# A change to a kernel

A Trainium2 kernel in raw Bass. Each change is traced through the code before it is run; then its result is given, and at the end why.

## The inputs

From the reference program:

~~~python
kernel_name = 'mk_adaln_d1_jaxref_r8_27b5dc'
~~~

The reference program's inputs, by name, type and shape:

~~~text
L0_attn_x: float32 [2, 2048, 256]
L0_attn_Wq: float32 [256, 256]
L0_attn_bq: float32 [256]
L0_attn_Wk: float32 [256, 256]
L0_attn_bk: float32 [256]
L0_attn_Wv: float32 [256, 256]
L0_attn_bv: float32 [256]
L0_attn_Wg: float32 [256, 256]
L0_attn_bg: float32 [256]
L0_attn_Wo: float32 [256, 256]
L0_attn_bo: float32 [256]
L0_ffn_W_up: float32 [1024, 256]
L0_ffn_W_gate: float32 [1024, 256]
L0_ffn_W_down: float32 [256, 1024]
L0_c: float32 [2, 256]
L0_wmod: float32 [256, 1536]
~~~

## The kernel

This version passes the check below. Parts that the changes do not touch are left out, as marked.

~~~python
import numpy as np
import concourse.bass as bass
from concourse import mybir
from contextlib import ExitStack
F32 = mybir.dt.float32
F16 = mybir.dt.float16
ALU = mybir.AluOpType
ACT = mybir.ActivationFunctionType
P = 128
B, T, D = 2, 2048, 256
H = 16
DK = D // H
CS = 64
E = 1024
DC = D // P
EC = E // P
TILES = 2
GT = TILES * P
# ... lines 19 to 24 stand in the diff
LN_EPS = 1e-5
Q_EPS = 1e-8
DEN_EPS = 1e-6
S_N = 2.0 ** 5
S_W = 2.0 ** 10
S_O = 2.0 ** 4
S_H = 2.0 ** -7
S_QKVG = S_N * S_W
S_Y = S_O * S_W
def constants():
# ... lines 35 to 42 left out
    rope *= np.float32(1.0 / S_QKVG)
    rope = rope.reshape(T // GT, TILES, P, 2 * DK).transpose(0, 2, 1, 3).copy()
    head = np.arange(P) // DK
    mask = np.concatenate([head[:, None] == head[None, :], head[:, None] == np.arange(HH)[None, :]], 1)
# ... lines 47 to 53 stand in the diff
            return ctx.enter_context(nc.sbuf_tensor(name, shape, dt))
        def sem(name):
            return ctx.enter_context(nc.semaphore(name))
        ident = sb("ident", [P, P])
        mask = sb("mask", [P, 2, VW])
# ... lines 59 to 65 stand in the diff
        wf32 = sb("wf32", [P, 3, DC * E])
        ba = sb("ba", [1, 4 * D])
        bo_rows = sb("bo_rows", [P, D])
# ... lines 69 to 79 stand in the diff
        wa_lo = sb("wa_lo", [P, B, DC, 4 * D], F16)
        wo_hi = sb("wo_hi", [P, B, DC, D], F16)
        wo_lo = sb("wo_lo", [P, B, DC, D], F16)
        bias_a = sb("bias_a", [P, 4 * D], F16)
# ... lines 84 to 90 stand in the diff
        prod3 = sb("prod3", [P, 2])
        below = sb("below", [P, DC * E], F16)
        w3 = sb("w3", [P, 3, DC * E], F16)
        w_up3 = w3[:, 0, :].rearrange("p (c e) -> p c e", c=DC)
        w_gate3 = w3[:, 1, :].rearrange("p (c e) -> p c e", c=DC)
        w_down3 = w3[:, 2, :].rearrange("p (e d) -> p e d", e=EC)
# ... lines 97 to 117 left out
        gated = sb("gated", [P, TILES, D])
# ... lines 119 to 125 left out
        h2_lo = sb("h2_lo", [P, DC, GT], F16)
        hid = sb("hid", [P, PAIRS, 2, GT])
        hid_hi = sb("hid_hi", [P, 2, EC, GT], F16)
# ... lines 129 to 137 stand in the diff
        ps_tr = bank[4][:, :].rearrange("p (c t) -> p c t", c=DC)
        ps_qk = bank[5]
        ps_vg = bank[6]
        ps_kv = bank[7][:, 0:2 * VW].rearrange("p (h v) -> p h v", h=2)
# ... lines 142 to 156 stand in the diff
        bo_scl, bo_hi_made, bo_lo_made = sem("bo_scl"), sem("bo_hi_made"), sem("bo_lo_made")
        abs_made, abs_added, scale_sum, scale_made, thr_made = [
            sem(n) for n in ("abs_made", "abs_added", "scale_sum", "scale_made", "thr_made")]
        below_made, ternary_made, gb_made = sem("below_made"), sem("ternary_made"), sem("gb_made")
        const_made = sem("const_made")
        picks_zeroed, picks_made = sem("picks_zeroed"), sem("picks_made")
        ln_stats = [sem(f"ln{i}_stats") for i in (1, 2)]
        ln_mv = [sem(f"ln{i}_mean_var") for i in (1, 2)]
        ln_var = [sem(f"ln{i}_var_scaled") for i in (1, 2)]
        ln_rstd = [sem(f"ln{i}_rstd") for i in (1, 2)]
        ln_done = [sem(f"ln{i}_normalised") for i in (1, 2)]
        n1_turned, n1_hi_made, n1_lo_made = sem("n1_turned"), sem("n1_hi_made"), sem("n1_lo_made")
        qk_projected, vg_projected = sem("qk_projected"), sem("vg_projected")
        rope_multiplied, rope_added, neg_made, exp_made, qk_made = [
            sem(n) for n in ("rope_multiplied", "rope_added", "neg_made", "exp_made", "qk_made")]
        v_copied, gate_made = sem("v_copied"), sem("gate_made")
        q_turned, q_copied = sem("q_turned"), sem("q_copied")
        kv_summed, kv_masked, state_made = sem("kv_summed"), sem("kv_masked"), sem("state_made")
        num_made, den_made, rden_made, num_gated, o_made = [
            sem(n) for n in ("num_made", "den_made", "rden_made", "num_gated", "o_made")]
        o_turned, o_hi_made, o_lo_made = sem("o_turned"), sem("o_hi_made"), sem("o_lo_made")
        y_made, x1_made = sem("y_made"), sem("x1_made")
        n2_turned, h2_made, h2_hi_made, h2_lo_made = [sem(n) for n in ("n2_turned", "h2_made", "h2_hi_made", "h2_lo_made")]
        up_made, gate_up_made, tanh_made, hid_part, hid_made, hid_hi_made, hid_lo_made = [
            sem(n) for n in ("up_made", "gate_up_made", "tanh_made", "hid_part", "hid_made", "hid_hi_made", "hid_lo_made")]
        y2_made, y2_gated, out_made = sem("y2_made"), sem("y2_gated"), sem("out_made")
# ... lines 183 to 185 left out
        def need(eng, semaphore, value):
            if not isinstance(value, int) or value > 0:
                eng.wait_ge(semaphore, value)
        def on(i, g):
# ... lines 190 to 200 stand in the diff
            for t in range(GROUPS - 1, GROUPS + 3):
                step(0, t)
        @block.sync
        def _(sp):
            def load_x(i, g):
                need(sp, ln_done[0], TILES * upto(i, g - 2))
                sp.dma_start(x_in[:, g % 2], x_v[g % 2, i + g // 2]).then_inc(x_loaded[g % 2], 16)
            def load_rope(i, g):
# ... lines 209 to 228 stand in the diff
                if on(i, k + 1) and k >= 0:
                    load_rope(i, k + 1)
                if on(i, k):
                    need(sp, x1_made, upto(i, k - 2))
                    sp.dma_start(x_res[:, k % 2], x_v[k % 2, i + k // 2]).then_inc(xr_loaded[k % 2], 16)
                if on(i, k - 3):
                    d = k - 3
                    sp.wait_ge(out_made, upto(i, d))
                    sp.dma_start(out_v[d % 2, i + d // 2], out_sb[:, d % 2]).then_inc(stored[d % 2], 16)
            steps(sp, step)
            for p in range(2):
                sp.wait_ge(stored[p], 16 * (GROUPS // 2))
        @block.gpsimd
        def _(pool):
            nc.gpsimd.memset(ones[:], 1.0).then_inc(const_made, 1)
            nc.gpsimd.memset(mean_mat[:], 1.0 / (D * E)).then_inc(const_made, 1)
            nc.gpsimd.memset(minus_half[:], -0.5).then_inc(const_made, 1)
            nc.gpsimd.memset(pick_a[:], 0.0).then_inc(picks_zeroed, 1)
            nc.gpsimd.memset(pick_o[:], 0.0).then_inc(picks_zeroed, 1)
            nc.gpsimd.memset(state[:, :, CH - 1], 0.0).then_inc(const_made, 1)
            nc.gpsimd.memset(v_ext[:, :, :, :, P:VW], 1.0).then_inc(const_made, 1)
            pool.wait_ge(picks_zeroed, 2)
# ... lines 251 to 258 stand in the diff
            pool.wait_ge(picks_made, n)
            def inverse_std(i, g, which):
                pool.wait_ge(ln_var[which], upto(i, g))
                nc.gpsimd.tensor_tensor(rstd[:, which], var_s[:, which], minus_half[:], ALU.pow)\
                  .then_inc(ln_rstd[which], 1)
            def step(i, k):
# ... lines 265 to 269 left out
                def add_rope(s):
                    pool.wait_ge(rope_multiplied, TILES * (upto(i, pr) - 1) + s + 1)
                    nc.gpsimd.tensor_tensor(rot[:, s], rot[:, s], neg[:, s], ALU.add).then_inc(rope_added, 1)
# ... lines 273 to 296 left out
                if on(i, dn):
                    pool.wait_ge(y2_gated, upto(i, dn))
                    need(pool, stored[dn % 2], 16 * (i + dn // 2))
                    nc.gpsimd.tensor_tensor(out_sb[:, dn % 2], y2g[:], x1[:, dn % 2], ALU.add).then_inc(out_made, 1)
# ... lines 301 to 306 left out
                    split_hidden(ff, 2)
                if on(i, at):
                    inverse_std(i, at, 1)
# ... lines 310 to 341 stand in the diff
                    act.wait_ge(neg_made, TILES * (upto(i, pr) - 1) + s + 1)
                    nc.scalar.activation(neg[:, s], neg[:, s], ACT.Exp).then_inc(exp_made, 1)
                def values_and_gate(s):
                    n = TILES * (upto(i, pr) - 1) + s + 1
                    act.wait_ge(vg_projected, n)
                    nc.scalar.activation(v_ext[:, pr % 2, s, :, 0:P],
                                         ps_vg[:, 0:D].rearrange("p (h v) -> p h v", h=2), ACT.Copy,
                                         scale=S_O / S_QKVG).then_inc(v_copied, 1)
                    nc.scalar.activation(gate_t[:, pr % 2, s], ps_vg[:, D:2 * D], ACT.Tanh,
                                         scale=0.5 / S_QKVG).then_inc(gate_made, 1)
# ... lines 352 to 357 left out
                def hidden_high(f, p):
                    act.wait_ge(hid_made, PAIRS * (upto(i, f) - 1) + p + 1)
                    nc.scalar.activation(hid_hi[:, f % 2, 2 * p:2 * p + 2], hid[:, p], ACT.Copy)\
                      .then_inc(hid_hi_made, 1)
                if on(i, at):
                    act.wait_ge(q_turned, upto(i, at))
                    nc.scalar.activation(q_t[:], ps_tr, ACT.Copy).then_inc(q_copied, 1)
                if on(i, dn):
# ... lines 366 to 371 stand in the diff
                        nc.scalar.activation(h2[:, c], ps_tr[:, c], ACT.Identity,
                                             scale=cb_scale[:, c, ff % 2:ff % 2 + 1],
                                             bias=sb_shift[:, c, ff % 2:ff % 2 + 1]).then_inc(h2_made, 1)
                    act.wait_ge(h2_made, DC * upto(i, ff))
                    nc.scalar.activation(h2_hi[:], h2[:], ACT.Copy).then_inc(h2_hi_made, 1)
                if on(i, pr):
                    keys_exp(1)
                if on(i, ff):
# ... lines 380 to 385 stand in the diff
                if on(i, at):
                    act.wait_ge(o_turned, upto(i, at))
                    nc.scalar.activation(o_hi[:], ps_tr, ACT.Copy).then_inc(o_hi_made, 1)
                if on(i, ff):
# ... lines 390 to 469 stand in the diff
                    nc.vector.tensor_scalar(thr[:, 0], scale3[:], 0.5, None, ALU.mult).then_inc(thr_made, 1)
                    nc.vector.tensor_scalar(thr[:, 1], scale3[:], -0.5, None, ALU.mult).then_inc(thr_made, 1)
                    nc.vector.tensor_scalar(tanh_scale[:], scale3[:, 0:1], 0.5 / S_N, None, ALU.mult).then_inc(thr_made, 1)
                    nc.vector.tensor_tensor(prod3[:, 0:1], scale3[:, 0:1], scale3[:, 1:2], ALU.mult).then_inc(thr_made, 1)
# ... lines 474 to 487 stand in the diff
            def mean_var(i, g, which):
                for s in range(TILES):
                    nc.vector.bn_aggr(mv[:, which, s], stats[:, which, s]).then_inc(ln_mv[which], 1)
                dve.wait_ge(ln_mv[which], TILES * upto(i, g))
                nc.vector.tensor_scalar(var_s[:, which], mv[:, which, :, 1], LN_EPS, S_N ** -2, ALU.add, ALU.mult)\
                  .then_inc(ln_var[which], 1)
            def normalise(i, g, which, src, dst):
                dve.wait_ge(ln_rstd[which], upto(i, g))
                for s in range(TILES):
                    nc.vector.tensor_scalar(dst[:, s], src[:, s], mv[:, which, s, 0:1], rstd[:, which, s:s + 1],
                                            ALU.subtract, ALU.mult).then_inc(ln_done[which], 1)
            def step(i, k):
# ... lines 500 to 532 left out
                def gate_num(s):
                    n = TILES * (upto(i, at) - 1) + s + 1
                    dve.wait_ge(num_made, n)
                    nc.vector.tensor_scalar(den[:, s].rearrange("p (h e) -> p h e", h=2), ps_num[s][:, :, P:VW],
                                            DEN_EPS, None, ALU.add).then_inc(den_made, 1)
# ... lines 538 to 545 left out
                    mask_state(0)
                if on(i, ff):
# ... lines 548 to 553 stand in the diff
                    negative(0)
                if on(i, at):
# ... lines 556 to 561 left out
                    dve.wait_ge(ln_stats[0], TILES * upto(i, nxt))
                if on(i, at):
# ... lines 564 to 569 stand in the diff
                    dve.wait_ge(h2_hi_made, upto(i, ff))
                    nc.vector.tensor_tensor(h2_lo[:], h2[:], h2_hi[:], ALU.subtract).then_inc(h2_lo_made, 1)
                if on(i, dn):
                    dve.wait_ge(y2_made, upto(i, dn))
                    need(dve, out_made, upto(i, dn) - 1)
                    nc.vector.tensor_tensor(y2g[:], ps_y2, gb_scaled[:, dn % 2:dn % 2 + 1].broadcast_to([P, TILES, D]),
                                            ALU.mult).then_inc(y2_gated, 1)
# ... lines 577 to 579 left out
                    negative(1)
                if on(i, at):
# ... lines 582 to 587 stand in the diff
                    elu_one(1)
                if on(i, ff):
                    silu_gate(ff, 1)
                if on(i, at):
                    dve.wait_ge(o_hi_made, upto(i, at))
                    nc.vector.tensor_tensor(o_lo[:], ps_tr, o_hi[:], ALU.subtract).then_inc(o_lo_made, 1)
                if on(i, ff):
                    silu_gate(ff, 2)
                if on(i, at):
                    dve.wait_ge(y_made, upto(i, at))
                    dve.wait_ge(xr_loaded[at % 2], 16 * (i + at // 2 + 1))
                    need(dve, out_made, upto(i, at) - 2)
                    nc.vector.scalar_tensor_tensor(x1[:, at % 2], ps_y, 1.0 / S_Y, x_res[:, at % 2], ALU.mult, ALU.add)\
                      .then_inc(x1_made, 1)
                    dve.wait_ge(x1_made, upto(i, at))
                    tile_stats(i, at, 1, x1[:, at % 2])
                    dve.wait_ge(ln_stats[1], TILES * upto(i, at))
# ... lines 605 to 653 stand in the diff
                        last = nc.tensor.transpose(ps_tr[:, c, s * P:(s + 1) * P], src[:, s, c * P:(c + 1) * P], ident[:])
# ... lines 655 to 666 stand in the diff
                        need(pe, x1_made, upto(i, pr - 2))
# ... lines 668 to 680 stand in the diff
                        need(pe, num_gated, TILES * (upto(i, at) - 1) - 1)
                        pe.wait_ge(v_copied, TILES * upto(i, at))
                    else:
                        pe.wait_ge(kv_masked, CH * (upto(i, at) - 1) + c)
                    for h in range(2):
                        last = nc.tensor.matmul(ps_kv[:, h], qk[r, at % 2, s, D + h * P:D + (h + 1) * P],
                                                v_ext[r, at % 2, s, h], start=c == 0 and h == 0, stop=c == CH - 1,
                                                skip_group_check=True)
                    last.then_inc(kv_summed, 1)
                def numerator(s):
# ... lines 691 to 696 left out
                    for c in (2 * s, 2 * s + 1):
                        r = CS * (c % 2)
                        for h in range(2):
                            last = nc.tensor.matmul(ps_num[s][r:r + CS, h], q_t[:, h, c * CS:(c + 1) * CS],
                                                    state[:, at % 2, c, h], start=True, stop=True)
                    last.then_inc(num_made, 1)
                def up_gate(p):
# ... lines 704 to 707 left out
                    for dst, w, sig in ((ps_up[p % 2], w_up3, up_made), (ps_gate[p % 2], w_gate3, gate_up_made)):
                        for e in range(2):
                            ee = slice((2 * p + e) * P, (2 * p + e + 1) * P)
                            for c in range(DC):
                                nc.tensor.matmul(dst[:, e], w[:, c, ee], h2_hi[:, c], start=c == 0, stop=False)
                                last = nc.tensor.matmul(dst[:, e], w[:, c, ee], h2_lo[:, c], start=False, stop=c == DC - 1)
                        last.then_inc(sig, 1)
                def down(s):
# ... lines 716 to 719 left out
                    for e in range(EC):
# ... lines 721 to 723 left out
                        last = nc.tensor.matmul(ps_y2[:, s], hid_lo[:, dn % 2, e, toks], w_down3[:, e],
                                                start=False, stop=e == EC - 1)
                    if s == TILES - 1:
                        last.then_inc(y2_made, 1)
                if on(i, at):
                    pe.wait_ge(qk_made, TILES * upto(i, at))
                    need(pe, n1_lo_made, upto(i, pr))
                    turn(qk[:, at % 2]).then_inc(q_turned, 1)
# ... lines 732 to 737 stand in the diff
                    down(0)
                if on(i, at):
# ... lines 740 to 744 left out
                if on(i, ff):
                    pe.wait_ge(ln_done[1], TILES * upto(i, ff))
                    need(pe, q_copied, upto(i, at))
                    turn(n2).then_inc(n2_turned, 1)
                if on(i, dn):
                    down(1)
# ... lines 751 to 760 stand in the diff
                    pe.wait_ge(o_made, TILES * upto(i, at))
                    need(pe, h2_made, DC * upto(i, ff))
                    turn(o).then_inc(o_turned, 1)
                if on(i, pr):
# ... lines 765 to 770 stand in the diff
                    for s in range(TILES):
                        toks = slice(s * P, (s + 1) * P)
# ... lines 773 to 776 left out
                        last = nc.tensor.matmul(ps_y[:, s], pick_o[:, at % 2], bias_o[:], start=False, stop=True)
                    last.then_inc(y_made, 1)
                if on(i, nxt):
# ... lines 780 to 788 stand in the diff
    a = {k.replace("L0_", ""): np.asarray(v) for k, v in inputs.items()}
    rope, mask, ident = constants()
    arrays = {
        "x": a["attn_x"],
        "w_attn": np.concatenate([a[f"attn_W{n}"].T for n in "qkvg"], 1),
        "w_out": a["attn_Wo"].T,
        "b_attn": np.concatenate([a[f"attn_b{n}"] for n in "qkvg"])[None],
        "b_out": a["attn_bo"][None],
        "w_up": a["ffn_W_up"].T,
        "w_gate": a["ffn_W_gate"].T,
        "w_down": a["ffn_W_down"].T,
        "c_t": a["c"].T,
        "w_mod": a["wmod"],
# ... lines 802 to 807 stand in the diff
    args = [nc.dram_tensor(f"in_{k}", v.shape, F32, kind="ExternalInput").ap() for k, v in arrays.items()]
    out = nc.dram_tensor("block_out", (B, T, D), F32, kind="ExternalOutput").ap()
# ... lines 810 to 812 left out
~~~

## The check

Each version is built for the chip and then run in the instruction-level simulator with its race detector on. The run must end, and the outputs must be finite and agree with the reference within bounds. A version can fail by a data race, a semaphore race, a deadlock, NaN or inf, wrong values, a read of memory that it has not written, or a refusal by the build. The simulator fills memory that was never written with NaN and refuses most reads of bytes that still belong to an earlier tile.

## Change 1, to the kernel above

~~~diff
--- before.py
+++ after.py
@@ -19,6 +19,7 @@
 CH = GT // CS
 GROUPS = B * T // GT
 FIRST = 5
+ABS_CUTS = 2
 PAIRS = EC // 2
 HH = P // DK
 VW = P + HH
@@ -47,7 +48,7 @@
     mask = np.stack([mask] * 2, 1).astype(np.float32)
     return rope, mask, np.eye(P, dtype=np.float32)
 def block_kernel(nc, x, w_attn, w_out, b_attn, b_out, w_up, w_gate, w_down, c_t, w_mod,
-                 rope_t, mask_t, ident_t, out):
+                 rope_t, mask_t, ident_t, batch_t, out):
     ctx = ExitStack()
     with ctx:
         def sb(name, shape, dt=F32):
@@ -59,7 +60,7 @@
         c_sb = sb("c_sb", [P, DC, B])
         c_th = sb("c_th", [P, DC, B])
         silu_c = sb("silu_c", [P, DC, B])
-        silu_rows = sb("silu_rows", [P, DC, B, P])
+        batch_rows = sb("batch_rows", [B, B, P])
         wmod = sb("wmod", [P, DC, 6 * D])
         wa32 = sb("wa32", [P, DC, 4 * D])
         wo32 = sb("wo32", [P, DC, D])
@@ -69,11 +70,13 @@
         ones = sb("ones", [1, P])
         mean_mat = sb("mean_mat", [P, P])
         shift = sb("shift", [P, DC, B, 4])
-        sa_rows = sb("sa_rows", [P, DC, P])
+        sa_rows = sb("sa_rows", [P, DC, 2, B, 32])
         ca_scale = sb("ca_scale", [P, DC, B])
         cb_scale = sb("cb_scale", [P, DC, B])
         sb_shift = sb("sb_shift", [P, DC, B])
-        gates = sb("gates", [P, B, 2, D])
+        gates = sb("gates", [B, 2 * D])
+        gate_sign = sb("gate_sign", [B, 2 * D])
+        gate_abs = sb("gate_abs", [B, 2 * D])
         gb_scaled = sb("gb_scaled", [P, B, D])
         bo_scaled = sb("bo_scaled", [P, D])
         wa_hi = sb("wa_hi", [P, B, DC, 4 * D], F16)
@@ -84,7 +87,7 @@
         bias_o = sb("bias_o", [P, D], F16)
         pick_a = sb("pick_a", [P, B, P], F16)
         pick_o = sb("pick_o", [P, B, P], F16)
-        abs_sums = sb("abs_sums", [P, 3, 4])
+        abs_sums = sb("abs_sums", [P, 3, ABS_CUTS])
         scale3 = sb("scale3", [P, 3])
         thr = sb("thr", [P, 2, 3])
         tanh_scale = sb("tanh_scale", [P, 1])
@@ -129,9 +132,8 @@
         hid_lo = sb("hid_lo", [P, 2, EC, GT], F16)
         y2g = sb("y2g", [P, TILES, D])
         out_sb = sb("out_sb", [P, 2, TILES, D])
-        gate_sign, gate_abs = hid[:, 0:B], hid[:, B:2 * B]
         wo_scaled = x1[:, 0]
-        abs_junk = gated[:].rearrange("p s d -> p (s d)")
+        abs_junk = hid[:, 0:2].rearrange("p a b c -> p (a b c)")
         bank = [ctx.enter_context(nc.psum_tensor(f"bank{i}", [P, 512], F32)) for i in range(8)]
         ps_up = [bank[0][:, :].rearrange("p (e t) -> p e t", e=2), bank[2][:, :].rearrange("p (e t) -> p e t", e=2)]
         ps_gate = [bank[1][:, :].rearrange("p (e t) -> p e t", e=2), bank[3][:, :].rearrange("p (e t) -> p e t", e=2)]
@@ -142,15 +144,20 @@
         ps_num = [bank[7][:, 0:2 * VW].rearrange("p (h v) -> p h v", h=2),
                   bank[5][:, 0:2 * VW].rearrange("p (h v) -> p h v", h=2)]
         ps_y = bank[5][:, :].rearrange("p (s d) -> p s d", s=TILES)
+        ps_mod = bank[7][:, 0:4 * DC * B].rearrange("p (c b n) -> p c b n", c=DC, b=B)
+        ps_gates = [bank[2], bank[3]]
         ps_y2 = bank[6][:, :].rearrange("p (s d) -> p s d", s=TILES)
-        s_small, s_wmod, s_wa, s_wo, s_wf = [sem(f"{n}_loaded") for n in ("small", "wmod", "w_attn", "w_out", "w_ffn")]
+        s_c, s_ident, s_ba, s_mask, s_batch, s_wmod_a, s_wmod_b, s_wa, s_wo = [
+            sem(f"{n}_loaded") for n in ("c", "ident", "b_attn", "mask", "batch_rows", "wmod_a", "wmod_b", "w_attn", "w_out")]
+        s_wf = [sem(f"w_ffn{m}_loaded") for m in range(3)]
         x_loaded = [sem(f"x_loaded{i}") for i in range(2)]
         xr_loaded = [sem(f"xr_loaded{i}") for i in range(2)]
         rope_loaded = [sem(f"rope_loaded{i}") for i in range(2)]
         stored = [sem(f"stored{i}") for i in range(2)]
-        c_tanh, silu_made, silu_rows_made = sem("c_tanh"), sem("silu_made"), sem("silu_rows_made")
-        mod_cols, mod_rows, shift_made, sa_made = sem("mod_cols"), sem("mod_rows"), sem("shift_made"), sem("sa_made")
-        scales_made, gates_part, gates_made = sem("scales_made"), sem("gates_part"), sem("gates_made")
+        c_tanh, silu_made = sem("c_tanh"), sem("silu_made")
+        mod_cols, gate_rows, shift_made, sa_made = sem("mod_cols"), sem("gate_rows"), sem("shift_made"), sem("sa_made")
+        ca_made, second_made, gates_spread = sem("ca_made"), sem("second_made"), sem("gates_spread")
+        gates_part, gates_made = sem("gates_part"), sem("gates_made")
         bias_sum, bias_hi, bias_lo = sem("bias_sum"), sem("bias_hi"), sem("bias_lo")
         wa_hi_made, wa_lo_made, wo_scl, wo_hi_made, wo_lo_made = [
             sem(n) for n in ("wa_hi_made", "wa_lo_made", "wo_scl", "wo_hi_made", "wo_lo_made")]
@@ -190,11 +197,9 @@
             return not isinstance(i, int) or 0 <= g < GROUPS
         def upto(i, g):
             return 2 * i + g + 1 if not isinstance(i, int) else max(0, min(g + 1, GROUPS))
-        def steps(eng, step, between=None):
+        def steps(eng, step):
             for t in range(-1, FIRST):
                 step(0, t)
-                if between:
-                    between(t)
             with eng.Fori(0, (GROUPS - 1 - FIRST) // 2) as i:
                 step(i, FIRST)
                 step(i, FIRST + 1)
@@ -209,20 +214,23 @@
                 need(sp, rope_multiplied, TILES * upto(i, g - 2))
                 sp.dma_start(rope[:, g % 2], rope_t[i + g // 2].rearrange("p (s c) -> p s c", s=TILES))\
                   .then_inc(rope_loaded[g % 2], 16)
-            sp.dma_start(c_sb[:], c_t.rearrange("(k p) b -> p k b", p=P)).then_inc(s_small, 16)
-            sp.dma_start(ident[:], ident_t).then_inc(s_small, 16)
-            sp.dma_start(ba[:], b_attn).then_inc(s_small, 16)
-            sp.dma_start(mask[:], mask_t).then_inc(s_small, 16)
-            sp.dma_start(wmod[:], w_mod.rearrange("(k p) n -> p k n", p=P)).then_inc(s_wmod, 16)
+            sp.dma_start(c_sb[:], c_t.rearrange("(k p) b -> p k b", p=P)).then_inc(s_c, 16)
             load_x(0, 0)
+            wmod_v = w_mod.rearrange("(k p) n -> p k n", p=P)
+            sp.dma_start(wmod[:, :, 0:2 * D], wmod_v[:, :, 0:2 * D]).then_inc(s_wmod_a, 16)
+            sp.dma_start(ident[:], ident_t).then_inc(s_ident, 16)
             sp.dma_start(wa32[:], w_attn.rearrange("(c p) n -> p c n", p=P)).then_inc(s_wa, 16)
+            sp.dma_start(ba[:], b_attn).then_inc(s_ba, 16)
             load_rope(0, 0)
+            sp.dma_start(wmod[:, :, 2 * D:6 * D], wmod_v[:, :, 2 * D:6 * D]).then_inc(s_wmod_b, 16)
             load_x(0, 1)
+            sp.dma_start(mask[:], mask_t).then_inc(s_mask, 16)
+            sp.dma_start(batch_rows[:], batch_t).then_inc(s_batch, 16)
             sp.dma_start(wo32[:], w_out.rearrange("(c p) n -> p c n", p=P)).then_inc(s_wo, 16)
             sp.dma_start(bo_rows[:], b_out.broadcast_to([P, D])).then_inc(s_wo, 16)
-            sp.dma_start(wf32[:, 0].rearrange("p (c e) -> p c e", c=DC), w_up.rearrange("(c p) e -> p c e", p=P)).then_inc(s_wf, 16)
-            sp.dma_start(wf32[:, 1].rearrange("p (c e) -> p c e", c=DC), w_gate.rearrange("(c p) e -> p c e", p=P)).then_inc(s_wf, 16)
-            sp.dma_start(wf32[:, 2].rearrange("p (e d) -> p e d", e=EC), w_down.rearrange("(e p) d -> p e d", p=P)).then_inc(s_wf, 16)
+            sp.dma_start(wf32[:, 0].rearrange("p (c e) -> p c e", c=DC), w_up.rearrange("(c p) e -> p c e", p=P)).then_inc(s_wf[0], 16)
+            sp.dma_start(wf32[:, 1].rearrange("p (c e) -> p c e", c=DC), w_gate.rearrange("(c p) e -> p c e", p=P)).then_inc(s_wf[1], 16)
+            sp.dma_start(wf32[:, 2].rearrange("p (e d) -> p e d", e=EC), w_down.rearrange("(e p) d -> p e d", p=P)).then_inc(s_wf[2], 16)
             def step(i, k):
                 if on(i, k + 1) and k >= 1:
                     load_x(i, k + 1)
@@ -251,8 +259,8 @@
             pool.wait_ge(const_made, 5)
             n = 0
             for b in range(B):
-                for row in (64 * b, 64 * b + 32):
-                    for pick, value in ((pick_a, S_N), (pick_o, S_O)):
+                for pick, value, rows in ((pick_a, S_N, (32 * b, 64 + 32 * b)), (pick_o, S_O, (64 * b, 64 * b + 32))):
+                    for row in rows:
                         need(pool, picks_made, n)
                         nc.gpsimd.memset(pick[row:row + 1, b, :], value).then_inc(picks_made, 1)
                         n += 1
@@ -310,32 +318,40 @@
             steps(pool, step)
         @block.scalar
         def _(act):
-            act.wait_ge(s_small, 4 * 16)
+            act.wait_ge(s_c, 16)
             nc.scalar.activation(c_th[:], c_sb[:], ACT.Tanh, scale=0.5).then_inc(c_tanh, 1)
-            act.wait_ge(scales_made, 1)
-            act.wait_ge(s_wa, 16)
-            for b in range(B):
-                for c in range(DC):
-                    nc.scalar.activation(wa_hi[:, b, c], wa32[:, c], ACT.Copy, scale=ca_scale[:, c, b:b + 1])\
-                      .then_inc(wa_hi_made, 1)
-            act.wait_ge(bias_sum, 2)
-            for half in range(2):
-                nc.scalar.activation(bias_a[:, 512 * half:512 * (half + 1)], bank[half][:], ACT.Copy, scale=S_W)\
-                  .then_inc(bias_hi, 1)
-            def setup(t):
-                if t == -1:
+            def sum_abs(m):
+                act.wait_ge(s_wf[m], 16)
+                width = DC * E // ABS_CUTS
+                for q in range(ABS_CUTS):
+                    need(act, abs_made, ABS_CUTS * m + q)
+                    nc.scalar.activation(abs_junk[:, 0:width], wf32[:, m, width * q:width * (q + 1)], ACT.Abs,
+                                         accum_out=abs_sums[:, m, q:q + 1]).then_inc(abs_made, 1)
+            def setup(place):
+                if place == "norm turned":
+                    act.wait_ge(ca_made, 1)
+                    act.wait_ge(s_wa, 16)
+                    for c in range(DC):
+                        nc.scalar.activation(wa_hi[:, 0, c], wa32[:, c], ACT.Copy, scale=ca_scale[:, c, 0:1])\
+                          .then_inc(wa_hi_made, 1)
+                    for half in range(2):
+                        act.wait_ge(bias_sum, half + 1)
+                        nc.scalar.activation(bias_a[:, 512 * half:512 * (half + 1)], bank[half][:], ACT.Copy, scale=S_W)\
+                          .then_inc(bias_hi, 1)
+                    for c in range(DC):
+                        nc.scalar.activation(wa_hi[:, 1, c], wa32[:, c], ACT.Copy, scale=ca_scale[:, c, 1:2])\
+                          .then_inc(wa_hi_made, 1)
+                if place == "first exp":
+                    sum_abs(0)
+                if place == "first values":
                     for b in range(B):
                         act.wait_ge(wo_scl, b + 1)
                         nc.scalar.activation(wo_hi[:, b], wo_scaled, ACT.Copy).then_inc(wo_hi_made, 1)
                     act.wait_ge(bo_scl, 2)
                     nc.scalar.activation(bias_o[:], bo_scaled[:], ACT.Copy).then_inc(bo_hi_made, 1)
-                    act.wait_ge(s_wf, 3 * 16)
-                    for m in range(3):
-                        for q in range(4):
-                            n = 4 * m + q
-                            need(act, abs_made, n)
-                            nc.scalar.activation(abs_junk, wf32[:, m, 512 * q:512 * (q + 1)], ACT.Abs,
-                                                 accum_out=abs_sums[:, m, q:q + 1]).then_inc(abs_made, 1)
+                if place == "second values":
+                    sum_abs(1)
+                    sum_abs(2)
             def step(i, k):
                 nxt, pr, at, ff, dn = k + 1, k, k - 1, k - 2, k - 3
                 def keys_exp(s):
@@ -366,6 +382,8 @@
                     hidden_high(dn, PAIRS - 1)
                 if on(i, pr):
                     keys_exp(0)
+                if k == 0:
+                    setup("first exp")
                 if on(i, ff):
                     act.wait_ge(n2_turned, upto(i, ff))
                     for c in range(DC):
@@ -380,6 +398,8 @@
                     tanh_up(0)
                 if on(i, pr):
                     values_and_gate(0)
+                if k == 0:
+                    setup("first values")
                 if on(i, ff):
                     hidden_high(ff, 0)
                     tanh_up(1)
@@ -390,80 +410,88 @@
                     hidden_high(ff, 1)
                 if on(i, pr):
                     values_and_gate(1)
+                if k == 0:
+                    setup("second values")
                 if on(i, ff):
                     tanh_up(2)
                     hidden_high(ff, 2)
                 if on(i, nxt):
                     act.wait_ge(n1_turned, upto(i, nxt))
                     nc.scalar.activation(n1_hi[:], ps_tr, ACT.Copy).then_inc(n1_hi_made, 1)
+                if k == -1:
+                    setup("norm turned")
                 if on(i, ff):
                     tanh_up(3)
-            steps(act, step, setup)
+            steps(act, step)
         @block.vector
         def _(dve):
             dve.wait_ge(c_tanh, 1)
             nc.vector.scalar_tensor_tensor(silu_c[:], c_th[:], 1.0, c_sb[:], ALU.add, ALU.mult).then_inc(silu_made, 1)
-            dve.wait_ge(silu_made, 1)
-            nc.vector.tensor_scalar(silu_rows[:].rearrange("p c b n -> p (c b) n"),
-                                    silu_c[:].rearrange("p c b -> p (c b)").unsqueeze(2).broadcast_to([P, DC * B, P]),
-                                    0.5, None, ALU.mult).then_inc(silu_rows_made, 1)
-            dve.wait_ge(mod_cols, 1)
-            nc.vector.tensor_scalar(shift[:], bank[4][:, 0:DC * B * 4].rearrange("p (c b n) -> p c b n", c=DC, b=B),
-                                    0.5, None, ALU.mult).then_inc(shift_made, 1)
-            dve.wait_ge(shift_made, 1)
-            nc.vector.tensor_scalar(ca_scale[:], shift[:, :, :, 1], 1.0, S_W, ALU.add, ALU.mult).then_inc(scales_made, 1)
-            nc.vector.tensor_scalar(cb_scale[:], shift[:, :, :, 3], 1.0, None, ALU.add).then_inc(scales_made, 1)
-            nc.vector.tensor_scalar(sb_shift[:], shift[:, :, :, 2], S_N, None, ALU.mult).then_inc(scales_made, 1)
-            for b in range(B):
-                nc.vector.tensor_copy(sa_rows[:, :, 64 * b:64 * (b + 1)],
-                                      shift[:, :, b, 0:1].broadcast_to([P, DC, 64])).then_inc(sa_made, 1)
-            dve.wait_ge(scales_made, 3)
-            dve.wait_ge(s_wa, 16)
-            for b in range(B):
+            def weights_low(b):
                 for c in range(DC):
                     dve.wait_ge(wa_hi_made, DC * b + c + 1)
                     nc.vector.scalar_tensor_tensor(wa_lo[:, b, c], wa32[:, c], ca_scale[:, c, b:b + 1], wa_hi[:, b, c],
                                                    ALU.mult, ALU.subtract).then_inc(wa_lo_made, 1)
-            for half in range(2):
-                dve.wait_ge(bias_hi, half + 1)
-                for b in range(B):
-                    r = slice(64 * b + 32, 64 * b + 64)
-                    cols = slice(512 * half, 512 * (half + 1))
-                    nc.vector.scalar_tensor_tensor(bias_a[r, cols], bank[half][r, :], S_W, bias_a[r, cols],
-                                                   ALU.mult, ALU.subtract).then_inc(bias_lo, 1)
-            def setup(t):
-                if t == -1:
-                    dve.wait_ge(mod_rows, 2)
+            def ternary(m):
+                need(dve, ternary_made, m)
+                nc.vector.tensor_scalar(below[:], wf32[:, m], thr[:, 1, m:m + 1], None, ALU.is_lt).then_inc(below_made, 1)
+                dve.wait_ge(below_made, m + 1)
+                nc.vector.scalar_tensor_tensor(w3[:, m], wf32[:, m], thr[:, 0, m:m + 1], below[:],
+                                               ALU.is_gt, ALU.subtract).then_inc(ternary_made, 1)
+            def setup(place):
+                if place == "normalised":
+                    dve.wait_ge(mod_cols, 1)
+                    nc.vector.tensor_scalar(shift[:, :, :, 0:2], ps_mod[:, :, :, 0:2], 0.5, None, ALU.mult).then_inc(shift_made, 1)
+                    dve.wait_ge(shift_made, 1)
+                    nc.vector.tensor_scalar(ca_scale[:], shift[:, :, :, 1], 1.0, S_W, ALU.add, ALU.mult).then_inc(ca_made, 1)
                     for b in range(B):
-                        rows = bank[2 + b][:, :].rearrange("p (k d) -> p k d", k=2)
-                        nc.vector.tensor_scalar(gate_sign[:, b], rows, 0.0, 2.0, ALU.is_ge, ALU.mult).then_inc(gates_part, 1)
-                        dve.wait_ge(gates_part, 2 * b + 1)
-                        nc.vector.scalar_tensor_tensor(gate_abs[:, b], gate_sign[:, b], 1.0, rows, ALU.subtract, ALU.mult)\
-                          .then_inc(gates_part, 1)
-                    dve.wait_ge(gates_part, 4)
-                    nc.vector.tensor_scalar(gate_sign, gate_sign, 1.0, None, ALU.subtract).then_inc(gates_part, 1)
-                    dve.wait_ge(gates_part, 5)
-                    nc.vector.scalar_tensor_tensor(gates[:], gate_abs, 0.25, gate_sign, ALU.max, ALU.mult).then_inc(gates_made, 1)
-                    dve.wait_ge(gates_made, 1)
+                        nc.vector.tensor_copy(sa_rows[:, :, :, b], shift[:, :, b, 0:1].unsqueeze(3)
+                                              .broadcast_to([P, DC, 2, 32])).then_inc(sa_made, 1)
+                if place == "norm split":
+                    dve.wait_ge(ca_made, 1)
+                    dve.wait_ge(s_wa, 16)
+                    weights_low(0)
+                    for half in range(2):
+                        cols = slice(512 * half, 512 * (half + 1))
+                        dve.wait_ge(bias_hi, half + 1)
+                        nc.vector.scalar_tensor_tensor(bias_a[64:P, cols], bank[half][64:P, :], S_W, bias_a[64:P, cols],
+                                                       ALU.mult, ALU.subtract).then_inc(bias_lo, 1)
+                    weights_low(1)
+                if place == "first rotated":
+                    dve.wait_ge(gate_rows, 1)
+                    nc.vector.tensor_scalar(gate_sign[:], bank[3][0:B, :], 0.0, 2.0, ALU.is_ge, ALU.mult).then_inc(gates_part, 1)
+                    dve.wait_ge(gates_part, 1)
+                    nc.vector.scalar_tensor_tensor(gate_abs[:], gate_sign[:], 1.0, bank[3][0:B, :], ALU.subtract, ALU.mult)\
+                      .then_inc(gates_part, 1)
+                    dve.wait_ge(gates_part, 2)
+                    nc.vector.tensor_scalar(gate_sign[:], gate_sign[:], 1.0, None, ALU.subtract).then_inc(gates_part, 1)
+                    dve.wait_ge(gates_part, 3)
+                    nc.vector.scalar_tensor_tensor(gates[:], gate_abs[:], 0.5, gate_sign[:], ALU.max, ALU.mult).then_inc(gates_made, 1)
+                    dve.wait_ge(mod_cols, 2)
+                    nc.vector.tensor_scalar(cb_scale[:], ps_mod[:, :, :, 3], 0.5, 1.0, ALU.mult, ALU.add).then_inc(second_made, 1)
+                    nc.vector.tensor_scalar(sb_shift[:], ps_mod[:, :, :, 2], 0.5 * S_N, None, ALU.mult).then_inc(second_made, 1)
+                if place == "second normalised":
+                    dve.wait_ge(gates_spread, B)
                     dve.wait_ge(s_wo, 32)
                     for b in range(B):
                         need(dve, wo_lo_made, b)
-                        nc.vector.scalar_tensor_tensor(wo_scaled, wo32[:], 0.5 * S_W,
-                                                       gates[:, b, 0:1].broadcast_to([P, DC, D]),
+                        nc.vector.scalar_tensor_tensor(wo_scaled, wo32[:], 0.25 * S_W,
+                                                       ps_gates[b][:, 0:D].unsqueeze(1).broadcast_to([P, DC, D]),
                                                        ALU.mult, ALU.mult).then_inc(wo_scl, 1)
+                        r = slice(64 * b, 64 * b + 64)
+                        nc.vector.scalar_tensor_tensor(bo_scaled[r], bo_rows[r], 0.5 * S_W, ps_gates[b][r, 0:D],
+                                                       ALU.mult, ALU.mult).then_inc(bo_scl, 1)
                         dve.wait_ge(wo_hi_made, b + 1)
                         nc.vector.tensor_tensor(wo_lo[:, b], wo_scaled, wo_hi[:, b], ALU.subtract).then_inc(wo_lo_made, 1)
-                    for b in range(B):
-                        r = slice(64 * b, 64 * b + 64)
-                        nc.vector.scalar_tensor_tensor(bo_scaled[r], bo_rows[r], S_W, gates[r, b, 0],
-                                                       ALU.mult, ALU.mult).then_inc(bo_scl, 1)
+                if place == "step 0":
+                    dve.wait_ge(s_mask, 16)
                     dve.wait_ge(bo_hi_made, 1)
                     for b in range(B):
                         r = slice(64 * b + 32, 64 * b + 64)
                         nc.vector.tensor_tensor(bias_o[r], bo_scaled[r], bias_o[r], ALU.subtract).then_inc(bo_lo_made, 1)
-                if t == 0:
-                    dve.wait_ge(abs_made, 12)
+                    dve.wait_ge(abs_made, 3 * ABS_CUTS)
                     nc.vector.tensor_reduce(scale3[:], abs_sums[:], axis=mybir.AxisListType.X, op=ALU.add).then_inc(abs_added, 1)
+                if place == "scales":
                     dve.wait_ge(scale_sum, 1)
                     nc.vector.tensor_scalar(scale3[:], bank[0][:, 0:3], Q_EPS, None, ALU.add).then_inc(scale_made, 1)
                     dve.wait_ge(scale_made, 1)
@@ -474,14 +502,10 @@
                     dve.wait_ge(thr_made, 4)
                     nc.vector.tensor_tensor(prod3[:, 1:2], prod3[:, 0:1], scale3[:, 2:3], ALU.mult).then_inc(thr_made, 1)
                     dve.wait_ge(thr_made, 5)
-                    nc.vector.tensor_scalar(gb_scaled[:], gates[:, :, 1], prod3[:, 1:2], 0.5 / S_H, ALU.mult, ALU.mult)\
-                      .then_inc(gb_made, 1)
-                    for m in range(3):
-                        need(dve, ternary_made, m)
-                        nc.vector.tensor_scalar(below[:], wf32[:, m], thr[:, 1, m:m + 1], None, ALU.is_lt).then_inc(below_made, 1)
-                        dve.wait_ge(below_made, m + 1)
-                        nc.vector.scalar_tensor_tensor(w3[:, m], wf32[:, m], thr[:, 0, m:m + 1], below[:],
-                                                       ALU.is_gt, ALU.subtract).then_inc(ternary_made, 1)
+                    for b in range(B):
+                        nc.vector.tensor_scalar(gb_scaled[:, b], ps_gates[b][:, D:2 * D], prod3[:, 1:2], 0.25 / S_H,
+                                                ALU.mult, ALU.mult).then_inc(gb_made, 1)
+                    ternary(0)
             def tile_stats(i, g, which, src):
                 for s in range(TILES):
                     nc.vector.bn_stats(stats[:, which, s], src[:, s]).then_inc(ln_stats[which], 1)
@@ -548,6 +572,10 @@
                     normalise(i, ff, 1, x1[:, ff % 2], n2)
                 if on(i, pr):
                     rotate(0)
+                if k == 0:
+                    setup("first rotated")
+                if k == 1:
+                    setup("scales")
                 if on(i, at):
                     mask_state(1)
                 if on(i, pr):
@@ -564,6 +592,8 @@
                     mask_state(3)
                 if on(i, pr):
                     rotate(1)
+                if k == 1:
+                    ternary(1)
                 if on(i, nxt):
                     mean_var(i, nxt, 0)
                 if on(i, ff):
@@ -582,6 +612,10 @@
                     gate_num(1)
                 if on(i, nxt):
                     normalise(i, nxt, 0, x_in[:, nxt % 2], n1)
+                if k == -1:
+                    setup("normalised")
+                if k == 0:
+                    setup("second normalised")
                 if on(i, ff):
                     silu_gate(ff, 0)
                 if on(i, pr):
@@ -605,49 +639,67 @@
                 if on(i, nxt):
                     dve.wait_ge(n1_hi_made, upto(i, nxt))
                     nc.vector.tensor_tensor(n1_lo[:], ps_tr, n1_hi[:], ALU.subtract).then_inc(n1_lo_made, 1)
+                if k == -1:
+                    setup("norm split")
+                if k == 0:
+                    setup("step 0")
+                if k == 1:
+                    ternary(2)
                 if on(i, at):
                     mean_var(i, at, 1)
-            steps(dve, step, setup)
+            steps(dve, step)
         @block.tensor
         def _(pe):
-            pe.wait_ge(s_wmod, 16)
-            pe.wait_ge(silu_made, 1)
-            for c in range(DC):
-                for n, which in enumerate((0, 1, 3, 4)):
+            def mod_columns(kinds):
+                for c in range(DC):
+                    for n, which in kinds:
+                        for kk in range(DC):
+                            col = which * D + c * P
+                            last = nc.tensor.matmul(ps_mod[:, c, :, n], wmod[:, kk, col:col + P], silu_c[:, kk],
+                                                    start=kk == 0, stop=kk == DC - 1)
+                last.then_inc(mod_cols, 1)
+            def setup(place):
+                if place == "norm turned":
+                    pe.wait_ge(s_wmod_a, 16)
+                    pe.wait_ge(silu_made, 1)
+                    mod_columns(((0, 0), (1, 1)))
+                    pe.wait_ge(sa_made, B)
+                    pe.wait_ge(s_wa, 16)
+                    pe.wait_ge(s_ba, 16)
+                    pe.wait_ge(const_made, 5)
+                    for half in range(2):
+                        cols = slice(512 * half, 512 * (half + 1))
+                        for c in range(DC):
+                            nc.tensor.matmul(bank[half][:], sa_rows[:, c].rearrange("p a b n -> p (a b n)"),
+                                             wa32[:, c, cols], start=c == 0, stop=False)
+                        nc.tensor.matmul(bank[half][:], ones[:], ba[:, cols], start=False, stop=True).then_inc(bias_sum, 1)
+                    pe.wait_ge(picks_made, 4 * B)
+                if place == "first projected":
+                    pe.wait_ge(s_wmod_b, 16)
                     for kk in range(DC):
-                        col = which * D + c * P
-                        dst = bank[4][:, 0:DC * B * 4].rearrange("p (c b n) -> p c b n", c=DC, b=B)[:, c, :, n]
-                        last = nc.tensor.matmul(dst, wmod[:, kk, col:col + P], silu_c[:, kk],
+                        rhs = wmod[:, kk].rearrange("p (n d) -> p n d", n=6)[:, 2::3, :]
+                        last = nc.tensor.matmul(bank[3][0:B, :].rearrange("p (n d) -> p n d", n=2), silu_c[:, kk], rhs,
                                                 start=kk == 0, stop=kk == DC - 1)
-            last.then_inc(mod_cols, 1)
-            pe.wait_ge(silu_rows_made, 1)
-            for b in range(B):
-                for kk in range(DC):
-                    rhs = wmod[:, kk].rearrange("p (n d) -> p n d", n=6)[:, 2::3, :]
-                    last = nc.tensor.matmul(bank[2 + b][:, :].rearrange("p (n d) -> p n d", n=2), silu_rows[:, kk, b], rhs,
-                                            start=kk == 0, stop=kk == DC - 1)
-                last.then_inc(mod_rows, 1)
-            pe.wait_ge(sa_made, 2)
-            pe.wait_ge(s_wa, 16)
-            pe.wait_ge(const_made, 5)
-            for half in range(2):
-                cols = slice(512 * half, 512 * (half + 1))
-                for c in range(DC):
-                    nc.tensor.matmul(bank[half][:], sa_rows[:, c], wa32[:, c, cols], start=c == 0, stop=False)
-                nc.tensor.matmul(bank[half][:], ones[:], ba[:, cols], start=False, stop=True).then_inc(bias_sum, 1)
-            def setup(t):
-                if t == -1:
-                    pe.wait_ge(wa_lo_made, B * DC)
-                    pe.wait_ge(bias_lo, 2 * B)
-                    pe.wait_ge(picks_made, 4 * B)
-                if t == 0:
+                    last.then_inc(gate_rows, 1)
+                    pe.wait_ge(shift_made, 1)
+                    mod_columns(((2, 3), (3, 4)))
+                if place == "gates":
+                    pe.wait_ge(gates_made, 1)
+                    pe.wait_ge(s_batch, 16)
+                    for b in range(B):
+                        nc.tensor.matmul(ps_gates[b][:], batch_rows[:, b], gates[:], start=True, stop=True).then_inc(gates_spread, 1)
+                if place == "step 0":
                     pe.wait_ge(abs_added, 1)
                     nc.tensor.matmul(bank[0][:, 0:3], mean_mat[:], scale3[:], start=True, stop=True).then_inc(scale_sum, 1)
+                if place == "before output":
                     pe.wait_ge(wo_lo_made, B)
                     pe.wait_ge(bo_lo_made, 2)
-                if t == 1:
+                if place == "before up":
+                    pe.wait_ge(ternary_made, 2)
+                if place == "before down":
                     pe.wait_ge(ternary_made, 3)
-                    pe.wait_ge(gb_made, 1)
+                    pe.wait_ge(gb_made, B)
+            pe.wait_ge(s_ident, 16)
             def turn(src):
                 for s in range(TILES):
                     for c in range(DC):
@@ -655,12 +707,16 @@
                 return last
             def step(i, k):
                 nxt, pr, at, ff, dn = k + 1, k, k - 1, k - 2, k - 3
-                def project(s, cols, dst, b, sig):
+                def project(s, cols, dst, b, sig, first):
                     toks = slice(s * P, (s + 1) * P)
+                    if first:
+                        pe.wait_ge(wa_lo_made, DC * (b + 1))
                     for c in range(DC):
                         nc.tensor.matmul(dst[:], n1_hi[:, c, toks], wa_hi[:, b, c, cols], start=c == 0, stop=False)
                         nc.tensor.matmul(dst[:], n1_hi[:, c, toks], wa_lo[:, b, c, cols], start=False, stop=False)
                         nc.tensor.matmul(dst[:], n1_lo[:, c, toks], wa_hi[:, b, c, cols], start=False, stop=False)
+                    if first:
+                        pe.wait_ge(bias_lo, 2)
                     nc.tensor.matmul(dst[:], pick_a[:, b], bias_a[:, cols], start=False, stop=True).then_inc(sig, 1)
                 def project_qk(s):
                     if s == 0:
@@ -668,13 +724,13 @@
                         pe.wait_ge(n1_lo_made, upto(i, pr))
                     else:
                         pe.wait_ge(rope_multiplied, TILES * (upto(i, pr) - 1) + 1)
-                    project(s, slice(0, 2 * D), ps_qk, pr % 2, qk_projected)
+                    project(s, slice(0, 2 * D), ps_qk, pr % 2, qk_projected, s == 0 and k in (0, 1))
                 def project_vg(s):
                     if s == 0:
                         need(pe, y2_gated, upto(i, dn))
                     else:
                         pe.wait_ge(gate_made, TILES * (upto(i, pr) - 1) + 1)
-                    project(s, slice(2 * D, 4 * D), ps_vg, pr % 2, vg_projected)
+                    project(s, slice(2 * D, 4 * D), ps_vg, pr % 2, vg_projected, False)
                 def sum_kv(c):
                     s, r = c // 2, slice(CS * (c % 2), CS * (c % 2 + 1))
                     if c == 0:
@@ -732,6 +788,10 @@
                     sum_kv(0)
                 if on(i, pr):
                     project_qk(0)
+                if k == 0:
+                    setup("first projected")
+                if k == 3:
+                    setup("before down")
                 if on(i, at):
                     sum_kv(1)
                 if on(i, dn):
@@ -751,10 +811,14 @@
                 if on(i, at):
                     numerator(0)
                     numerator(1)
+                if k == 2:
+                    setup("before up")
                 if on(i, ff):
                     up_gate(0)
                 if on(i, pr):
                     project_vg(0)
+                if k == 0:
+                    setup("gates")
                 if on(i, ff):
                     up_gate(1)
                 if on(i, at):
@@ -765,6 +829,8 @@
                     project_vg(1)
                 if on(i, ff):
                     up_gate(2)
+                if k == 1:
+                    setup("before output")
                 if on(i, at):
                     pe.wait_ge(o_lo_made, upto(i, at))
                     pe.wait_ge(num_gated, TILES * upto(i, at))
@@ -780,9 +846,13 @@
                     pe.wait_ge(ln_done[0], TILES * upto(i, nxt))
                     need(pe, o_lo_made, upto(i, at))
                     turn(n1).then_inc(n1_turned, 1)
+                if k == -1:
+                    setup("norm turned")
+                if k == 0:
+                    setup("step 0")
                 if on(i, ff):
                     up_gate(3)
-            steps(pe, step, setup)
+            steps(pe, step)
 def kernel(**inputs):
     import concourse.bacc as bacc
     from concourse.bass_utils import run_bass_kernel_spmd
@@ -802,6 +872,7 @@
         "rope_t": rope.reshape(T // GT, P, TILES * 2 * DK),
         "mask_t": mask,
         "ident_t": ident,
+        "batch_t": np.repeat(np.eye(B, dtype=np.float32)[:, :, None], P, 2),
     }
     arrays = {k: np.ascontiguousarray(v) for k, v in arrays.items()}
     nc = bacc.Bacc("TRN2", target_bir_lowering=False, num_devices=1)
~~~

### Trace

1. Hunks in order.
 - `ABS_CUTS = 2`; new DRAM input `batch_t`.
 - `silu_rows` becomes `batch_rows` [2,2,128]; `sa_rows` becomes [P,2,2,2,32]; `gates`, `gate_sign`, `gate_abs` become [2,512]; `abs_sums` becomes [P,3,2]; `abs_junk` moves to `hid[:, 0:2]`.
 - `ps_mod` in bank 7, `ps_gates` in banks 2 and 3.
 - `s_small`, `s_wmod`, `s_wf` are split; `scales_made` becomes `ca_made` and `second_made`.
 - `steps` loses `between`; setup moves inside the steps under `k == ...`.
 - SP: loads reordered. Pool: `pick_a` rows change. ACT, DVE, PE: setup split into places. Host: the `batch_t` array.

2. Do the `k ==` tests ever meet a loop value? `steps` calls `step(0, t)` for t = -1..4, then `step(i, 5)` and `step(i, 6)`, then t = 15..18. The tests use -1, 0, 1, 2, 3, each reached once, in the prologue. Each setup block runs once.

3. Split loads: which reader waits for which? `c_sb`: ACT waits `s_c`; DVE reads it after `c_tanh`. `ident`: PE waits `s_ident` before its first turn. `ba`: PE waits `s_ba`. `mask`: DVE waits `s_mask` at k=0, and masking of the state starts at k=1. `batch_rows`: PE waits `s_batch`. `wmod` columns 0:512 serve kinds 0 and 1 under `s_wmod_a`; `[:, 2::3, :]` and kinds 3 and 4 lie in 512:1536 under `s_wmod_b`. For `wf32`, ACT waits `s_wf[m]`, and DVE reads it after `abs_made` reached 6. Every semaphore with one DMA is waited at 16 and `s_wo` with two at 32, so no partial count can pass.

4. Step k=-1, for a cycle. PE turns n1, then does kinds 0 and 1 (`mod_cols`=1), then waits `sa_made` 2. DVE after normalising waits `mod_cols` 1, makes `shift`, `ca_scale` and two `sa_rows` copies, and only then waits `n1_hi_made`. ACT needs `n1_turned`, which PE issued earlier, then `ca_made`. ACT runs wa_hi(0), bias halves, wa_hi(1); DVE runs weights_low(0), bias low, weights_low(1). `wa_hi_made` reaches 2 before the bias work, and ACT never waits on DVE after `ca_made`. PE also needs `picks_made` 8: per b, two picks by two rows, so 8. No cycle.

5. Bias layout. `p a b n` flattens to rows a*64 + b*32 + n. Batch 0 owns 0..31 and 64..95, batch 1 owns 32..63 and 96..127. ACT writes all rows as the high part; DVE overwrites 64:P with the residue. `pick_a` takes rows 32b and 64+32b, one of each. `pick_o` keeps 64b and 64b+32, and `bias_o` rows 64b+32 on hold its residue. They agree. The copy's shapes are [P,2,2,32] on both sides.

6. First projection. `first` is true at s=0, k=0 or 1. At k=0, `wa_lo_made` must reach 2, at k=1 it must reach 4; DVE increments it in that order of batches. `bias_lo` reaches 2, one per half. Later projections stand behind these on PE's queue.

7. Scale of the gates. `silu_c` is twice silu, so bank 3 holds twice the old rows. The floor goes from 0.25 to 0.5, `0.5 * S_W` to `0.25 * S_W`, the output bias `S_W` to `0.5 * S_W`, `0.5 / S_H` to `0.25 / S_H`. `shift` keeps 0.5; `cb_scale` and `sb_shift` apply 0.5 directly. All are consistent. `batch_rows[:, b]` is eye[k,b] over 128 columns, so the spread gives every partition row b of `gates`. K = 2 on both operands.

8. Step k=0, for a cycle. PE: project_qk(0), gate rows into bank 3 (`gate_rows`=1), wait `shift_made`, kinds 3 and 4 (`mod_cols`=2). DVE after rotate(0) needs exactly these. PE "gates" waits `gates_made`, already ahead on DVE. DVE at "second normalised" waits `gates_spread` 2, then `wo_hi_made` 1, 2. ACT makes those after values_and_gate(0), which needs PE's project_vg(0), placed before "gates", and after keys_exp(1), which needs negative(1), placed on DVE before "second normalised". elu_one(1) comes after, but ACT does not wait on it there. `bo_scl` 2 comes before DVE's last wait `wo_hi_made` 2, or alongside it; ACT asks it only after the second wo_hi. DVE "step 0" waits `abs_made` 6 = 3*2, produced after ACT's values_and_gate(1). PE asks `abs_added` after its turn of n1, so `n1_hi_made` is not held. Project_qk(1)'s place is left out; rotate(1) does not feed "gates" in either position.

9. Bank lifetimes. Bank 3 rows are read by DVE until `gate_abs`; PE overwrites them after `gates_made`. Banks 2 and 3 then hold gates until `gb_scaled` at k=1; up_gate(1) first writes them at k=2, behind `ternary_made` 2, which DVE raises after `gb_scaled`. Bank 0: PE's scale matmul waits `abs_added`, issued by DVE after its bias reads, and PE has waited `bias_lo` 2. Bank 7: PE's second `mod_columns` waits `shift_made`. sum_kv starts at k=1 behind `qk_made`, raised after DVE's two `second_made` reads. In `mod_columns` each start/stop pair is closed before the next; by the Trainium skill on PSUM, `first_mm` clears bits and leaves data, so earlier columns survive. No DVE operation takes two PSUM inputs.

10. `second_made` is waited nowhere, where the old DVE waited `scales_made` 3. Can ACT read `cb_scale` or `sb_shift` too early? ACT reads them at k=2 after `n2_turned`, which needs `ln_done[1]` from DVE normalise at k=2. Between lie all of DVE's k=1 work and several cross-engine waits. The Trainium skill states that the Vector queue is strict FIFO, and that a next op waits for the pipe to empty; its warning concerns a directly following op, with one intervening op enough. The order is thus carried by `ln_done[1]`. A detector demanding a direct wait is the remaining doubt; PE's overwrite of `ps_vg` behind `gate_made` alone, though `v_copied` read it too, shows the same in-order reliance.

11. `abs_junk`: `hid[:, 0:2]` is 2*2*256 = 1024 wide, and width is 2048/2 = 1024. Each pass waits for the previous. `hid` is next used at k=2, after `abs_made` 6. `wo_scaled` is `x1[:, 0]`; its second write waits `wo_lo_made` 1, and x1 for group 0 is written by DVE at k=1, after its `wo_hi_made` 2 wait.

12. Ternary. `below` is reused only after `ternary_made` m. PE waits 2 at k=2 before up_gate(0), and 3 plus `gb_made` 2 at k=3 before down(0). "before output" waits `wo_lo_made` 2 and `bo_lo_made` 2 ahead of ps_y at k=1. The counts match. SBUF grows about 1000 bytes per partition.

13. No fault remains standing. The riskiest new access is ACT's read of `cb_scale` with `second_made` unwaited; it is closed by `act.wait_ge(n2_turned, upto(i, ff))` through `ln_done[1]` and Vector order. The forecast is a pass.

Verdict before the run: it passes the check (chance of passing: 80 in 100).

### Result

The version passed the check.

## Why change 1 passed

A near version failed with a data race:

~~~text
RaceCondition: Single-core race (core 0)
READ(ident) without proper synchronization with prior op WRITE(ident) that updates small_loaded to 16, but this READ only waited on small_loaded >= 0. The prior op is SDMA packets on HWDGE queue of SP (qSPDynamicHW) engines 0,1,2,3,4,5,6,7,8,9,10,11,12,13,14,15 (#3 on engine 0).
Prior Instruction I-55 :  SP DMACopy out=[dt.float32@ident_set:[[128, 128], [1, 128]]] in=[dt.float32@in_ident_t_set:[[128, 128], [1, 128]]] queue=qSPDynamicHW mode=Copy oob_is_err=True cce_op=AluOpType.bypass single_packet=False ant_dge_precooked=True  update:S[small_loaded]+=16
[cut]
~~~

From that version to this one (the hunks that bear on the fault; 9 others are left out):

~~~diff
--- before.py
+++ after.py
@@ -148,6 +148,6 @@
         ps_gates = [bank[2], bank[3]]
         ps_y2 = bank[6][:, :].rearrange("p (s d) -> p s d", s=TILES)
-        s_c, s_small, s_wmod_a, s_wmod_b, s_wa, s_wo = [
-            sem(f"{n}_loaded") for n in ("c", "small", "wmod_a", "wmod_b", "w_attn", "w_out")]
+        s_c, s_ident, s_ba, s_mask, s_batch, s_wmod_a, s_wmod_b, s_wa, s_wo = [
+            sem(f"{n}_loaded") for n in ("c", "ident", "b_attn", "mask", "batch_rows", "wmod_a", "wmod_b", "w_attn", "w_out")]
         s_wf = [sem(f"w_ffn{m}_loaded") for m in range(3)]
         x_loaded = [sem(f"x_loaded{i}") for i in range(2)]
@@ -219,12 +219,12 @@
             wmod_v = w_mod.rearrange("(k p) n -> p k n", p=P)
             sp.dma_start(wmod[:, :, 0:2 * D], wmod_v[:, :, 0:2 * D]).then_inc(s_wmod_a, 16)
-            sp.dma_start(ident[:], ident_t).then_inc(s_small, 16)
+            sp.dma_start(ident[:], ident_t).then_inc(s_ident, 16)
             sp.dma_start(wa32[:], w_attn.rearrange("(c p) n -> p c n", p=P)).then_inc(s_wa, 16)
-            sp.dma_start(ba[:], b_attn).then_inc(s_small, 16)
+            sp.dma_start(ba[:], b_attn).then_inc(s_ba, 16)
             load_rope(0, 0)
             sp.dma_start(wmod[:, :, 2 * D:6 * D], wmod_v[:, :, 2 * D:6 * D]).then_inc(s_wmod_b, 16)
             load_x(0, 1)
-            sp.dma_start(mask[:], mask_t).then_inc(s_small, 16)
-            sp.dma_start(batch_rows[:], batch_t).then_inc(s_small, 16)
+            sp.dma_start(mask[:], mask_t).then_inc(s_mask, 16)
+            sp.dma_start(batch_rows[:], batch_t).then_inc(s_batch, 16)
             sp.dma_start(wo32[:], w_out.rearrange("(c p) n -> p c n", p=P)).then_inc(s_wo, 16)
             sp.dma_start(bo_rows[:], b_out.broadcast_to([P, D])).then_inc(s_wo, 16)
@@ -665,5 +666,5 @@
                     pe.wait_ge(sa_made, B)
                     pe.wait_ge(s_wa, 16)
-                    pe.wait_ge(s_small, 4 * 16)
+                    pe.wait_ge(s_ba, 16)
                     pe.wait_ge(const_made, 5)
                     for half in range(2):
@@ -698,4 +700,5 @@
                     pe.wait_ge(ternary_made, 3)
                     pe.wait_ge(gb_made, B)
+            pe.wait_ge(s_ident, 16)
             def turn(src):
                 for s in range(TILES):
~~~

The change takes away the old cover for `ident`. The passing kernel loaded it under `s_small`; ACT opened with `act.wait_ge(s_small, 4 * 16)`, and PE reached its first `turn` only behind work that depended on `c_tanh`. Now ACT waits only `s_c`, and PE's first `turn(n1)`, at k=-1, comes before `setup("norm turned")`. The line that keeps it right is `pe.wait_ge(s_ident, 16)`, ahead of every transpose.

The near version lacked that line. Its PE wait, `pe.wait_ge(s_small, 4 * 16)`, stood inside "norm turned", after the transposes. The message agrees: `READ(ident)` "only waited on small_loaded >= 0" while the load "updates small_loaded to 16". The reader is likely `turn(n1)`; the message as shown names only the DMA.

Four loads shared `small_loaded` there. The DMA skill page says that with two DMAs in flight on one semaphore, increments of the later one can fill the count. A wait for 16 on it would thus not have proved `ident` landed (not run). This version gives `ident`, `ba`, `mask` and `batch_rows` a semaphore each, waited at 16. The deciding rule, a read must be ordered behind its load's completion, which the full increment shows, comes from the message and that page.

On a chip. No chip run of this version is shown, and a pass in the simulator leaves that open.

The trace in hindsight. The forecast was right. Step 3 decided it: "PE waits `s_ident` before its first turn" is the line whose absence failed the near version. Step 13 ranks the unwaited `second_made` as the riskiest access; the result settles that doubt, left open in step 10: the race detector accepted the order through `ln_done[1]` and `n2_turned`. Recounted: 8 picks, 1024 columns of `abs_junk`, `abs_made` 6, and SBUF growth of 1000 bytes (-1024 for the rows, +2048 for the gates, -24 for `abs_sums`) all hold. Step 3 on where masking starts and step 9 on who raises `qk_made` rest partly on left-out lines.

To carry over. When a setup phase is split so that an engine starts its main work earlier, check that each loaded constant has a wait on its own load before that engine's first read, and that loads in flight together on one semaphore are waited for at their total, not at a partial count.
